# Order of the vector engine's closing operations in the second attention stage

A Trainium2 kernel in raw Bass, reviewed for correctness before it was run.

## The reference

~~~python
import numpy as np
import jax
import jax.numpy as jnp
def _softmax(x, axis=-1):
    return jax.nn.softmax(x, axis=axis)
def _gelu(x):
    return jax.nn.gelu(x, approximate=True)
def _silu(x):
    return jax.nn.silu(x)
def _sigmoid(x):
    return jax.nn.sigmoid(x)
def _layernorm(x, axis=-1, eps=1e-05):
    m = jnp.mean(x, axis=axis, keepdims=True)
    v = jnp.var(x, axis=axis, keepdims=True)
    return (x - m) / jnp.sqrt(v + eps)
def _scatter_add(tgt, idx, src, axis=0):
    return tgt.at[idx].add(src)
def _segment_sum(src, seg, n):
    return jax.ops.segment_sum(src, seg, n)
kernel_name = 'mk_vit_tower_d1_tok_img512_r4_b00faf'
def setup_inputs(seed: int=0):
    np.random.seed(seed)
    _w = jnp.asarray
    def _rec_inputs():
        import jax
        import jax.numpy as jnp
        _rk = jax.random.key(seed)
        x = -0.000190493 + 0.999948 * jax.random.normal(jax.random.fold_in(_rk, 1), (128, 2, 104, 104), jnp.float32)
        return x
    x = _rec_inputs()
    def _L0_tok_setup():
        import jax, jax.numpy as jnp
        import numpy as np
        HP = 4
        PATCH = 8
        EPS = 1e-07
        def _shifts(x):
            h, w = (x.shape[2], x.shape[3])
            pad2 = ((0, 0), (0, 0))
            left_up = jnp.pad(x[:, :, HP:, :w - HP], pad2 + ((0, HP), (HP, 0)))
            right_up = jnp.pad(x[:, :, HP:, HP:], pad2 + ((0, HP), (0, HP)))
            left_down = jnp.pad(x[:, :, :h - HP, :w - HP], pad2 + ((HP, 0), (HP, 0)))
            right_down = jnp.pad(x[:, :, :h - HP, HP:], pad2 + ((HP, 0), (0, HP)))
            return (left_up, right_up, left_down, right_down)
        key = jax.random.key(seed)
        k1, k2, k3, k4 = jax.random.split(key, 4)
        B, C, S = (128, 2, 104)
        embed_dim = 128
        x = jax.random.normal(k1, (B, C, S, S), dtype=jnp.float32)
        gamma = 1.0 + 0.05 * jax.random.normal(k2, (10, S, S), dtype=jnp.float32)
        beta = 0.05 * jax.random.normal(k3, (10, S, S), dtype=jnp.float32)
        W = 0.02 * jax.random.normal(k4, (embed_dim, 10, PATCH, PATCH), dtype=jnp.float32)
        b = jnp.zeros((embed_dim,), dtype=jnp.float32)
        return {'x': x, 'gamma': gamma, 'beta': beta, 'W': W, 'b': b}
    _L0_tok_all = _L0_tok_setup()
    _L0_tok_in = {k: v for k, v in _L0_tok_all.items() if k in ('gamma', 'beta', 'W', 'b')}
    del _L0_tok_all
    def _L0_attn_setup():
        import jax, jax.numpy as jnp
        import numpy as np
        import math
        E = 128
        H = 8
        D = E // H
        C = 32
        NH = 5
        B, S = (4, 512)
        key = jax.random.key(seed)
        k0, k1, k2, k3 = jax.random.split(key, 4)
        x = jax.random.normal(k0, (B, S, E), jnp.float32)
        Wq = jax.random.normal(k1, (E, E), jnp.float32) * 0.02
        bq = jnp.zeros((E,), jnp.float32)
        Wv = jax.random.normal(k2, (E, E), jnp.float32) * 0.02
        bv = jnp.zeros((E,), jnp.float32)
        hyperplanes = jax.random.normal(k3, (D + 1, NH), jnp.float32)
        return {'x': x, 'Wq': Wq, 'bq': bq, 'Wv': Wv, 'bv': bv, 'hyperplanes': hyperplanes}
    _L0_attn_all = _L0_attn_setup()
    _L0_attn_in = {k: v for k, v in _L0_attn_all.items() if k in ('Wq', 'bq', 'Wv', 'bv', 'hyperplanes')}
    del _L0_attn_all
    def _L0_ffn_setup():
        import jax, jax.numpy as jnp
        import numpy as np
        B, S, D, H, E = (4, 512, 128, 8, 8)
        FF = 4 * D
        HD = D // H
        EPS = 1e-05
        def _layernorm(x, g, b):
            mu = jnp.mean(x, axis=-1, keepdims=True)
            var = jnp.mean((x - mu) ** 2, axis=-1, keepdims=True)
            return (x - mu) * jax.lax.rsqrt(var + EPS) * g + b
        key = jax.random.key(seed)
        ks = jax.random.split(key, 16)
        s = 0.02
        return {'x': jax.random.normal(ks[0], (B, S, D), dtype=jnp.float32), 'ln1_g': jnp.ones((D,), jnp.float32), 'ln1_b': jnp.zeros((D,), jnp.float32), 'Wq': jax.random.normal(ks[1], (D, D), jnp.float32) * s, 'bq': jnp.zeros((D,), jnp.float32), 'Wk': jax.random.normal(ks[2], (D, D), jnp.float32) * s, 'bk': jnp.zeros((D,), jnp.float32), 'Wv': jax.random.normal(ks[3], (D, D), jnp.float32) * s, 'bv': jnp.zeros((D,), jnp.float32), 'Wo': jax.random.normal(ks[4], (D, D), jnp.float32) * s, 'bo': jnp.zeros((D,), jnp.float32), 'gate_W': jax.random.normal(ks[5], (D, E), jnp.float32) * s, 'gate_b': jnp.zeros((E,), jnp.float32), 'W1': jax.random.normal(ks[6], (E, D, FF), jnp.float32) * s, 'b1': jnp.zeros((E, FF), jnp.float32), 'W2': jax.random.normal(ks[7], (E, FF, D), jnp.float32) * s, 'b2': jnp.zeros((E, D), jnp.float32)}
    _L0_ffn_all = _L0_ffn_setup()
    _L0_ffn_in = {k: v for k, v in _L0_ffn_all.items() if k in ('ln1_g', 'ln1_b', 'Wq', 'bq', 'Wk', 'bk', 'Wv', 'bv', 'Wo', 'bo', 'gate_W', 'gate_b', 'W1', 'b1', 'W2', 'b2')}
    del _L0_ffn_all
    return {'x': x, 'L0_tok_gamma': _L0_tok_in['gamma'], 'L0_tok_beta': _L0_tok_in['beta'], 'L0_tok_W': _L0_tok_in['W'], 'L0_tok_b': _L0_tok_in['b'], 'L0_attn_Wq': _L0_attn_in['Wq'], 'L0_attn_bq': _L0_attn_in['bq'], 'L0_attn_Wv': _L0_attn_in['Wv'], 'L0_attn_bv': _L0_attn_in['bv'], 'L0_attn_hyperplanes': _L0_attn_in['hyperplanes'], 'L0_ffn_ln1_g': _L0_ffn_in['ln1_g'], 'L0_ffn_ln1_b': _L0_ffn_in['ln1_b'], 'L0_ffn_Wq': _L0_ffn_in['Wq'], 'L0_ffn_bq': _L0_ffn_in['bq'], 'L0_ffn_Wk': _L0_ffn_in['Wk'], 'L0_ffn_bk': _L0_ffn_in['bk'], 'L0_ffn_Wv': _L0_ffn_in['Wv'], 'L0_ffn_bv': _L0_ffn_in['bv'], 'L0_ffn_Wo': _L0_ffn_in['Wo'], 'L0_ffn_bo': _L0_ffn_in['bo'], 'L0_ffn_gate_W': _L0_ffn_in['gate_W'], 'L0_ffn_gate_b': _L0_ffn_in['gate_b'], 'L0_ffn_W1': _L0_ffn_in['W1'], 'L0_ffn_b1': _L0_ffn_in['b1'], 'L0_ffn_W2': _L0_ffn_in['W2'], 'L0_ffn_b2': _L0_ffn_in['b2']}
def reference(x, L0_tok_gamma, L0_tok_beta, L0_tok_W, L0_tok_b, L0_attn_Wq, L0_attn_bq, L0_attn_Wv, L0_attn_bv, L0_attn_hyperplanes, L0_ffn_ln1_g, L0_ffn_ln1_b, L0_ffn_Wq, L0_ffn_bq, L0_ffn_Wk, L0_ffn_bk, L0_ffn_Wv, L0_ffn_bv, L0_ffn_Wo, L0_ffn_bo, L0_ffn_gate_W, L0_ffn_gate_b, L0_ffn_W1, L0_ffn_b1, L0_ffn_W2, L0_ffn_b2):
    import jax
    import jax.numpy as jnp
    def _L0_tok_ref(x, gamma, beta, W, b):
        import jax, jax.numpy as jnp
        import numpy as np
        HP = 4
        PATCH = 8
        EPS = 1e-07
        def _shifts(x):
            h, w = (x.shape[2], x.shape[3])
            pad2 = ((0, 0), (0, 0))
            left_up = jnp.pad(x[:, :, HP:, :w - HP], pad2 + ((0, HP), (HP, 0)))
            right_up = jnp.pad(x[:, :, HP:, HP:], pad2 + ((0, HP), (0, HP)))
            left_down = jnp.pad(x[:, :, :h - HP, :w - HP], pad2 + ((HP, 0), (HP, 0)))
            right_down = jnp.pad(x[:, :, :h - HP, HP:], pad2 + ((HP, 0), (0, HP)))
            return (left_up, right_up, left_down, right_down)
        lu, ru, ld, rd = _shifts(x)
        concat = jnp.concatenate((x, lu, ru, ld, rd), axis=1)
        mean = jnp.mean(concat, axis=(1, 2, 3), keepdims=True)
        var = jnp.var(concat, axis=(1, 2, 3), keepdims=True)
        normed = (concat - mean) * jax.lax.rsqrt(var + EPS)
        normed = normed * gamma[None] + beta[None]
        y = jax.lax.conv_general_dilated(normed, W, window_strides=(PATCH, PATCH), padding='VALID', dimension_numbers=('NCHW', 'OIHW', 'NCHW'))
        y = y + b[None, :, None, None]
        B, E = (y.shape[0], y.shape[1])
        y = y.reshape(B, E, -1).transpose(0, 2, 1)
        return y
    def _L0_attn_ref(x, Wq, bq, Wv, bv, hyperplanes):
        import jax, jax.numpy as jnp
        import numpy as np
        import math
        E = 128
        H = 8
        D = E // H
        C = 32
        NH = 5
        B, S = (4, 512)
        b_, s_, e_ = x.shape
        q = (x @ Wq + bq).reshape(b_, s_, H, D)
        v = (x @ Wv + bv).reshape(b_, s_, H, D)
        qa = jnp.concatenate([q, jnp.ones((b_, s_, H, 1), q.dtype)], axis=-1)
        proj = jnp.einsum('bshe,ey->bshy', qa, hyperplanes)
        bits = (proj >= 0).astype(jnp.int32)
        buckets = jnp.einsum('bshy,y->bsh', bits, 2 ** jnp.arange(NH, dtype=jnp.int32))
        bkt = jnp.transpose(buckets, (0, 2, 1))
        qh = jnp.transpose(q, (0, 2, 1, 3))
        vh = jnp.transpose(v, (0, 2, 1, 3))
        scores = jnp.einsum('bhid,bhjd->bhij', qh, qh) / math.sqrt(E)
        same = (bkt[:, :, :, None] == bkt[:, :, None, :]).astype(scores.dtype)
        att = jax.nn.softmax(scores * (C - 2.0 + same), axis=-1)
        out = jnp.einsum('bhij,bhjd->bhid', att, vh)
        return jnp.transpose(out, (0, 2, 1, 3)).reshape(b_, s_, e_)
    def _L0_ffn_ref(x, ln1_g, ln1_b, Wq, bq, Wk, bk, Wv, bv, Wo, bo, gate_W, gate_b, W1, b1, W2, b2):
        import jax, jax.numpy as jnp
        import numpy as np
        B, S, D, H, E = (4, 512, 128, 8, 8)
        FF = 4 * D
        HD = D // H
        EPS = 1e-05
        def _layernorm(x, g, b):
            mu = jnp.mean(x, axis=-1, keepdims=True)
            var = jnp.mean((x - mu) ** 2, axis=-1, keepdims=True)
            return (x - mu) * jax.lax.rsqrt(var + EPS) * g + b
        b, s, d = x.shape
        q = (x @ Wq + bq).reshape(b, s, H, HD)
        k = (x @ Wk + bk).reshape(b, s, H, HD)
        v = (x @ Wv + bv).reshape(b, s, H, HD)
        scores = jnp.einsum('bqhd,bkhd->bhqk', q, k) / jnp.sqrt(jnp.float32(HD))
        attn = jax.nn.softmax(scores, axis=-1)
        o = jnp.einsum('bhqk,bkhd->bqhd', attn, v).reshape(b, s, d) @ Wo + bo
        h = _layernorm(x + o, ln1_g, ln1_b)
        t = h.reshape(b * s, d)
        probs = jax.nn.softmax(t @ gate_W + gate_b, axis=-1)
        idx = jnp.argmax(probs, axis=-1)
        gw = jnp.max(probs, axis=-1)
        hid = jax.nn.gelu(jnp.einsum('nd,edf->enf', t, W1) + b1[:, None, :])
        out_all = jnp.einsum('enf,efd->end', hid, W2) + b2[:, None, :]
        onehot = jax.nn.one_hot(idx, E, dtype=t.dtype)
        out = jnp.einsum('ne,end->nd', onehot, out_all)
        out = out * gw[:, None]
        return out.reshape(b, s, d)
    h = _L0_tok_ref(x, L0_tok_gamma, L0_tok_beta, L0_tok_W, L0_tok_b)
    h = h + _L0_attn_ref(_layernorm(h, axis=-1), L0_attn_Wq, L0_attn_bq, L0_attn_Wv, L0_attn_bv, L0_attn_hyperplanes)
    h = h + _L0_ffn_ref(_layernorm(h, axis=-1), L0_ffn_ln1_g, L0_ffn_ln1_b, L0_ffn_Wq, L0_ffn_bq, L0_ffn_Wk, L0_ffn_bk, L0_ffn_Wv, L0_ffn_bv, L0_ffn_Wo, L0_ffn_bo, L0_ffn_gate_W, L0_ffn_gate_b, L0_ffn_W1, L0_ffn_b1, L0_ffn_W2, L0_ffn_b2)
    return h
_drawn_inputs = setup_inputs
def setup_inputs(seed=0):
    import zlib
    import numpy as np
    out = dict(_drawn_inputs(seed))
    spreads = {'L0_tok_b': (0.0, 0.1),
     'L0_attn_bq': (0.0, 0.585),
     'L0_attn_bv': (0.0, 0.1),
     'L0_ffn_ln1_g': (1.0, 0.6),
     'L0_ffn_ln1_b': (0.0, 0.648),
     'L0_ffn_bq': (0.0, 0.8),
     'L0_ffn_bk': (0.0, 0.8),
     'L0_ffn_bv': (0.0, 0.8),
     'L0_ffn_bo': (0.0, 0.785),
     'L0_ffn_gate_b': (0.0, 0.1),
     'L0_ffn_b1': (0.0, 0.8),
     'L0_ffn_b2': (0.0, 0.1)}
    factors = {'L0_attn_hyperplanes': 8.0,
     'L0_ffn_Wq': 8.0,
     'L0_ffn_Wk': 8.0,
     'L0_ffn_Wv': 8.0,
     'L0_ffn_Wo': 8.0,
     'L0_ffn_W1': 2.902,
     'L0_ffn_W2': 2.667}
    for name, (base, spread) in spreads.items():
        noise = np.random.default_rng([zlib.crc32(name.encode()), seed]).standard_normal(out[name].shape)
        drawn = base * np.exp(spread * noise) if base else spread * noise
        out[name] = jnp.asarray(drawn.astype(out[name].dtype))
    for name, factor in factors.items():
        out[name] = (out[name] * factor).astype(out[name].dtype)
    return out
~~~

## The kernel before

This version deadlocked:

~~~text
DeadlockException: Deadlock detected!
simulate(): machine quiescent with 21 timeline(s) still parked — deadlock:
  core 0 I-10060: parked on SemWait { wait: SyncWait { sync_type: semaphore, id: 200, ant_name: Some("att_den"), wait_mode: sem_ge_imm, wait_value: Some(64), wait_reg: None }, receive_overhead_ns: 11 }
  core 0 I-10477: parked on SemWait { wait: SyncWait { sync_type: semaphore, id: 213, ant_name: Some("att_tn2"), wait_mode: sem_ge_imm, wait_value: Some(63), wait_reg: None }, receive_overhead_ns: 8 }
  core 0 I-5864: parked on SemWait { wait: SyncWait { sync_type: semaphore, id: 176, ant_name: Some("att_tt"), wait_mode: sem_ge_imm, wait_value: Some(63), wait_reg: None }, receive_overhead_ns: 0 }
  core 0 I-7774: parked on DeviceAcquire { device: Engine { engine: PE, component: WAIT_STAGE }, role: OTHER, parts: DeviceParts { mask: 65535, mode: 0 } }
  core 0 I-7774: parked on SemWait { wait: SyncWait { sync_type: semaphore, id: 213, ant_name: Some("att_tn2"), wait_mode: sem_ge_imm, wait_value: Some(63), wait_reg: None }, receive_overhead_ns: 29 }
  core 0 I-7775: parked on DeviceAcquire { device: Engine { engine: PE, component: WAIT_STAGE }, role: OTHER, parts: DeviceParts { mask: 65535, mode: 0 } }
  core 0 I-7777: parked on DeviceAcquire { device: Engine { engine: PE, component: WAIT_STAGE }, role: OTHER, parts: DeviceParts { mask: 65535, mode: 0 } }
[cut]
~~~

Parts that the change does not touch are left out, as marked.

~~~python
from contextlib import ExitStack
import concourse.bass as bass
import numpy as np
from concourse import mybir
F32 = mybir.dt.float32
BF16 = mybir.dt.bfloat16
I32 = mybir.dt.int32
U32 = mybir.dt.uint32
ALU = mybir.AluOpType
ACT = mybir.ActivationFunctionType
AX = mybir.AxisListType
IMG, CH, SIDE, HP, PATCH = 128, 2, 104, 4, 8
GRID = SIDE // PATCH
T = GRID * GRID
NBLK = GRID + 1
E = 128
H, D = 8, 16
SRC = 5
PAIRS = IMG // 2
N2 = 2 * T
TP = 192
REM = T - 128
NT = IMG * T
TILES = NT // 128
NE, FF = 8, 512
SLOTS = TILES + NE - 1
CT = 13
NC = TILES // CT
EPS_TOK, EPS_LN = 1e-7, 1e-5
# ... lines 30 to 48 left out
RSQRT_OPS = 11
def hold(pool, passed):
    pool.sem_inc(passed, 1)
class Names:
    def __init__(self, nc, ctx, stage):
        self.nc, self.ctx, self.stage, self.sems = nc, ctx, stage, {}
    def sem(self, name):
        if name not in self.sems:
            self.sems[name] = self.ctx.enter_context(self.nc.semaphore(f"{self.stage}_{name}"))
# ... lines 58 to 64 left out
    def sb(self, name, shape, dt=F32):
        return self.ctx.enter_context(self.nc.sbuf_tensor(f"{self.stage}_{name}", shape, dt))
    def ps(self, name, shape, dt=F32):
        return self.ctx.enter_context(self.nc.psum_tensor(f"{self.stage}_{name}", shape, dt))
def patch_tokens(nc, hT, ident, ximg, xblk, xpatch, gam, bet, wtok, btok, rows_dram):
    NCH = 8
    RC = CH * SIDE // NCH
    NALL = 2 * SRC * SIDE * SIDE
    INN = SIDE - 2 * HP
    WSUM = CH * (2 * SIDE * SIDE + 2 * INN * SIDE + INN * INN)
    with ExitStack() as ctx:
# ... lines 76 to 187 left out
        NW = 4
        ring = xi[:, :, :].rearrange("p a b -> p (a b)")
        XB = NBLK * IMG
        XP = GRID * IMG
# ... lines 192 to 198 left out
        NB = 5
# ... lines 200 to 274 left out
PARTS = 3
Q_OF = (0, 0, 1, 1, 0, 2)
K_OF = (0, 1, 0, 1, 2, 0)
KQ = len(Q_OF) * D
KB = KQ + D
UNITS = 8
def attention(nc, hT, ident, mats, weights, cols, scratch, lsh, tT_dram):
    stage = "lsh" if lsh else "att"
    scale = 1.0 / float(np.sqrt(E)) if lsh else 0.25
    NSIDE = 1 if lsh else 2
    NP = PARTS + 1 if lsh else 2 * PARTS
    LOADS = (2 * len(Q_OF) + 2) if lsh else 2 * len(Q_OF)
    with ExitStack() as ctx:
# ... lines 288 to 290 left out
        wv = n.sb("wv", [128, E])
        wk = n.sb("wk", [128, E]) if not lsh else None
        wo = n.sb("wo", [128, E]) if not lsh else None
        hyp = n.sb("hyp", [128, E]) if lsh else None
        col = n.sb("col", [128, 8])
# ... lines 296 to 302 left out
        NXH = 2 if lsh else 4
        xh = [n.sb(f"xh{p}", [128, N2]) for p in range(NXH)]
        qf = n.sb("qf", [128, N2])
        kf = n.sb("kf", [128, N2]) if not lsh else None
        rst = n.sb("rst", [128, N2])
        att = n.sb("att", [128, N2])
# ... lines 309 to 323 left out
        rec = n.sb("rec", [128, N2])
        if not lsh:
            oh, yy, cent2, sqr2, nrm2, tt = (n.sb(x, [128, N2]) for x in ("oh", "yy", "cent2", "sqr2", "nrm2", "tt"))
            var2, rstd2 = (n.sb(x, [128, 4]) for x in ("var2", "rstd2"))
        g0, g1 = n.ps("g0", [128, 512]), n.ps("g1", [128, 512])
        ps_s = [n.ps("s0", [128, 512])]
        ps_f = n.ps("f", [128, 512]) if lsh else None
        if not lsh:
            ps_s.append(n.ps("s1", [128, 512]))
        NS = len(ps_s)
        ps_tm, ps_tr = n.ps("tm", [128, 512]), n.ps("tr", [128, 512])
        ps_o = [n.ps(f"o{g}", [128, 512]) for g in range(2)]
        CONST = len(weights) + 4
# ... lines 337 to 350 left out
        UNROLL = 2 if lsh else 4
        def pairs(eng, head, step):
            head()
            step(0, 0, 0)
            step(1, 1, 0)
            with eng.Fori(0, (PAIRS - 4) // UNROLL) as it:
                for k in range(UNROLL):
                    step(it * UNROLL + (2 + k), (2 + k) % 4, it * (UNROLL // 2) + (2 + k) // 2)
            step(PAIRS - 2, (PAIRS - 2) % 4, (PAIRS - 2) // 2)
            step(PAIRS - 1, (PAIRS - 1) % 4, (PAIRS - 1) // 2)
        def is_last(i, k):
            return isinstance(i, int) and i + k >= PAIRS
        def first(i):
            return isinstance(i, int) and i == 0
        with nc.Block() as block:
            @block.sync
            def _(sp):
# ... lines 368 to 393 left out
                def step(i, m, half):
                    if not is_last(i, 2):
                        stack(i + 2, m % 2)
                    if not lsh and not first(i) and not first(i - 1):
                        sp.wait_ge(sem("tt"), i - 1)
                        sp.dma_start(tT_dram[:, bass.ds((i - 2) * N2, N2)], tt[:]).then_inc(sem("out"), 16)
                pairs(sp, head, step)
                if not lsh:
                    for i in (PAIRS - 2, PAIRS - 1):
                        sp.wait_ge(sem("tt"), i + 1)
                        sp.dma_start(tT_dram[:, i * N2:(i + 1) * N2], tt[:]).then_inc(sem("out"), 16)
                    sp.wait_ge(sem("out"), 16 * PAIRS)
            @block.tensor
            def _(pe):
# ... lines 408 to 541 left out
                def step(i, m, half):
                    par = m % 2
                    next_step()
                    have_a, have_v = not is_last(i, 2), not is_last(i, 1)
                    for u in range(UNITS):
                        if u < 6:
# ... lines 548 to 550 left out
                        if u > 0:
                            weighted(i, par, u - 1)
                        elif not first(i):
                            weighted(i - 1, 1 - par, UNITS - 1)
                        transposes(i, u)
                        later = not lsh and not first(i)
                        if u == 0 and have_a:
                            mean(i, 0 if lsh else 1)
                        if u == 1 and not first(i):
                            finish(i)
                        if u == 2 and have_a:
# ... lines 562 to 583 left out
                pairs(pe, head, step)
                weighted(PAIRS - 1, 1, UNITS - 1)
                next_step()
                finish(PAIRS)
                if not lsh:
                    for k in range(4):
                        output(PAIRS, k)
            @block.scalar
            def _(act):
# ... lines 593 to 604 left out
                        last = fn(prob[u % 2][:, x * T:(x + 1) * T], src[:, x * T:(x + 1) * T], ACT.Exp,
                                  bias=nm[u % 2][:, x:x + 1], scale=scale)
                    last.then_inc(sem("exp"), 1)
                def rest_keys(i, u):
                    n_u = i * UNITS + u
                    act.wait_ge(sem("t"), n_u + 1)
                    after(act, sem("pv"), n_u - 1)
                    fn(ptr[u % 2][0:REM, :], ps_tr[0:REM, 0:2 * TP], ACT.Copy).then_inc(sem("tr_read"), 1)
                def square(i):
                    act.wait_ge(sem("cent"), i + 3)
                    after(act, sem("var"), i + 2)
                    fn(sqr[:], cent[:], ACT.Square).then_inc(sem("sq"), 1)
                def with_bias(i, dst, g, bias, name, done):
                    act.wait_ge(sem(name), i + 3)
                    parts_made(act, i + 2)
                    fn(dst[:], g[:, 0:N2], ACT.Identity, bias=col[:, bias:bias + 1]).then_inc(sem(done), 1)
                def v_copy(i, par, im, g):
                    act.wait_ge(sem("v"), 2 * i + 3 + im)
                    if im == 0:
                        after(act, sem("pv"), UNITS * i)
                    fn(vm[par][:, im, :, 0:D], g[:, 0:E].rearrange("p (h d) -> p h d", d=D), ACT.Copy)
                    fn(vr[par][0:REM, im, :, 0:D], g[0:REM, E:2 * E].rearrange("p (h d) -> p h d", d=D),
                       ACT.Copy).then_inc(sem("v_copied"), 1)
                def head():
                    consts(act)
                    for a in (-2, -1):
                        square(a)
                        with_bias(a, qf, g1, 0, "q", "qf")
                        if lsh:
                            with_bias(a, prj, g0, 1, "pr", "prc")
                        else:
                            with_bias(a, kf, g0, 1, "k", "kf")
                    v_copy(-1, 0, 0, g1)
                    v_copy(-1, 0, 1, g0)
                    if lsh:
                        factors(0, 0)
                        factors(0, 1)
                def step(i, m, half):
                    have_a, have_v = not is_last(i, 2), not is_last(i, 1)
                    for u in range(UNITS):
                        exponentials(i, u)
                        if lsh and u < 6:
                            factors(i, u + 2)
                        elif lsh and have_v:
                            factors(i + 1, u - 6)
                        if u == 0 and not first(i):
                            outputs(i)
                        if u == 2 and have_a:
                            square(i)
                        if u == 5 and have_a:
                            with_bias(i, qf, g1, 0, "q", "qf")
                        if u == 6 and have_v:
                            v_copy(i, (m + 1) % 2, 0, g0)
                        if u == 6 and have_a:
                            if lsh:
                                with_bias(i, prj, g1, 1, "pr", "prc")
                            else:
                                with_bias(i, kf, g1, 1, "k", "kf")
                        if u == 6 and not lsh and not first(i):
                            square2(i)
                        if u == 7 and have_v:
                            v_copy(i, (m + 1) % 2, 1, g0 if lsh else g1)
                        rest_keys(i, u)
                def outputs(i):
                    act.wait_ge(sem("pv"), UNITS * i)
                    after(act, sem("den"), i - 1)
                    fn(osb[:, 1, :], ps_o[1][:, 0:N2], ACT.Copy).then_inc(sem("o1"), 1)
                def square2(i):
                    act.wait_ge(sem("cent2"), i)
                    after(act, sem("var2"), i - 1)
                    fn(sqr2[:], cent2[:], ACT.Square).then_inc(sem("sq2"), 1)
                pairs(act, head, step)
                outputs(PAIRS)
                if not lsh:
                    square2(PAIRS)
            @block.vector
            def _(dve):
                def row_max(i, u):
                    n_u = i * UNITS + u
                    dve.wait_ge(sem("s"), n_u + 1)
                    if lsh:
                        dve.wait_ge(sem("f_read"), n_u + 1)
                        after(dve, sem("exp"), n_u - 1)
                        nc.vector.scalar_tensor_tensor(scr[u % 2][:], fac[u % 2][:], 30.0, ps_s[0][:, 0:3 * T],
                                                       ALU.max, ALU.mult).then_inc(sem("scr"), 1)
                        dve.wait_ge(sem("scr"), n_u + 1)
                    src = scr[u % 2] if lsh else ps_s[u % NS]
                    nc.vector.tensor_reduce(mx[u % 2][:], src[:, 0:3 * T].rearrange("p (x t) -> p x t", t=T),
                                            AX.X, ALU.max).then_inc(sem("mx"), 1)
                    dve.wait_ge(sem("mx"), n_u + 1)
                    after(dve, sem("exp"), n_u - 1)
                    nc.vector.tensor_scalar(nm[u % 2][:], mx[u % 2][:], -scale, None, ALU.mult).then_inc(sem("nm"), 1)
                def main_keys(i, u):
                    n_u = i * UNITS + u
                    dve.wait_ge(sem("t"), n_u + 1)
                    after(dve, sem("pv"), n_u - 1)
                    nc.vector.tensor_copy(ptm[u % 2][:], ps_tm[:, 0:2 * TP]).then_inc(sem("tm_read"), 1)
                def center(i, g):
                    dve.wait_ge(sem("mean"), i + 3)
                    after(dve, sem("sq"), i + 2)
                    after(dve, sem("xh"), i + 2)
                    nc.vector.tensor_tensor(cent[:], h_of(i + 2), g[:, 0:N2], ALU.subtract).then_inc(sem("cent"), 1)
                def deviation(i, g, v, y, ready, copied, spread_done, done, nth):
                    dve.wait_ge(sem(ready), nth + 1)
                    nc.vector.tensor_scalar(v[:], g[:, 0:4], EPS_LN, None, ALU.add).then_inc(sem(copied), 1)
                    dve.wait_ge(sem(copied), nth + 1)
                    after(dve, sem(spread_done), nth)
                    rsqrt(nc, dve, sem(done), nth * RSQRT_OPS, v[:], y[:], nwt[:], nbits[:])
                def normal(i, m, g):
                    dve.wait_ge(sem("rbc"), i + 3)
                    dve.wait_ge(sem("cent"), i + 3)
                    if not first(i + 2):
                        after(dve, sem("v"), 2 * (i + 3 - NXH))
                        if not lsh:
                            after(dve, sem("yy"), i + 3 - NXH)
                            after(dve, sem("k"), i + 3 - NXH)
                        after(dve, sem("q"), i + 3 - NXH)
                    nc.vector.tensor_tensor(xh[(m + 2) % NXH][:], cent[:], g[:, 0:N2], ALU.mult).then_inc(sem("xh"), 1)
                def outputs(i):
                    dve.wait_ge(sem("pv"), UNITS * i)
                    after(dve, sem("den"), i - 1)
                    nc.vector.tensor_copy(osb[:, 0, :], ps_o[0][:, 0:N2]).then_inc(sem("o0"), 1)
                def divide(i):
                    dve.wait_ge(sem("den"), i)
                    after(dve, sem("tn"), i - 1)
                    nc.vector.reciprocal(rec[:], g1[:, 0:N2]).then_inc(sem("rec"), 1)
                    dve.wait_ge(sem("rec"), i)
                    dve.wait_ge(sem("num"), i)
                    if not lsh:
                        after(dve, sem("oh"), i - 1)
                    nc.vector.tensor_tensor(att[:], g0[:, 0:N2], rec[:], ALU.mult).then_inc(sem("tn"), 1)
                    if lsh:
                        dve.wait_ge(sem("tn"), i)
                        nc.vector.scalar_tensor_tensor(h_of(i - 1), att[:], col[:, 2:3], h_of(i - 1),
                                                       ALU.add, ALU.add).then_inc(sem("hnew"), 1)
                def residual(i, m):
                    dve.wait_ge(sem("wo"), i)
                    after(dve, sem("mean2"), i - 1)
                    after(dve, sem("cent2"), i - 1)
                    nc.vector.scalar_tensor_tensor(yy[:], g0[:, 0:N2], col[:, 3:4], xh[(m + 3) % 4][:],
                                                   ALU.add, ALU.add).then_inc(sem("yy"), 1)
                def center2(i):
                    dve.wait_ge(sem("mean2"), i)
                    dve.wait_ge(sem("yy"), i)
                    after(dve, sem("sq2"), i - 1)
                    after(dve, sem("tn2"), i - 1)
                    nc.vector.tensor_tensor(cent2[:], yy[:], g0[:, 0:N2], ALU.subtract).then_inc(sem("cent2"), 1)
                def normal2(i):
                    dve.wait_ge(sem("rbc2"), i)
                    dve.wait_ge(sem("cent2"), i)
                    after(dve, sem("tt"), i - 1)
                    nc.vector.tensor_tensor(nrm2[:], cent2[:], g0[:, 0:N2], ALU.mult).then_inc(sem("tn2"), 1)
                gm = g0 if lsh else g1
                def head():
                    for b in [parts, *vm, *vr, *ptr]:
                        nc.vector.memset(b[:], 0.0)
                    nc.vector.memset(ptm[0][:], 0.0)
                    if lsh:
                        for b in kb:
                            nc.vector.memset(b[:], 0.0)
                    last = nc.vector.memset(ptm[1][:], 0.0).then_inc(sem("zdone"), 1)
                    dve.wait_ge(sem("zdone"), 1)
                    for b in (*vm, *vr):
                        last = nc.vector.memset(b[:, :, :, D:D + 1], 1.0)
                    last.then_inc(sem("zero"), 1)
                    consts(dve)
                    for a in (-2, -1):
                        center(a, g0)
                        deviation(a, g1, var, rstd, "var", "vcp", "rbc", "rs", a + 2)
                        normal(a, a, g0)
                    row_max(0, 0)
                def step(i, m, half):
                    have_a, have_v = not is_last(i, 2), not is_last(i, 1)
                    for u in range(UNITS):
                        if u < 7:
                            row_max(i, u + 1)
                        elif have_v:
                            row_max(i + 1, 0)
                        later = not lsh and not first(i)
                        if u == 0 and not first(i):
                            outputs(i)
                        if u == 0 and later and not first(i - 1):
                            normal2(i - 1)
                        if u == 1 and have_a:
                            center(i, gm)
                        if u == 2 and not first(i):
                            divide(i)
                        if u == 3 and have_a:
                            deviation(i, g1, var, rstd, "var", "vcp", "rbc", "rs", i + 2)
                        if u == 4 and have_a:
                            normal(i, m, gm)
                        if u == 4 and later:
                            residual(i, m)
                        if u == 5 and later:
                            center2(i)
                        if u == 7 and later:
                            deviation(i, g0, var2, rstd2, "var2", "vcp2", "rbc2", "rs2", i - 1)
                        main_keys(i, u)
                pairs(dve, head, step)
                outputs(PAIRS)
                divide(PAIRS)
                if lsh:
                    dve.wait_ge(sem("hnew"), PAIRS)
                else:
                    normal2(PAIRS - 1)
                    residual(PAIRS, PAIRS % 4)
                    center2(PAIRS)
                    deviation(PAIRS, g0, var2, rstd2, "var2", "vcp2", "rbc2", "rs2", PAIRS - 1)
                    normal2(PAIRS)
            @block.gpsimd
            def _(pool):
                def split(i, src, ready, base, k):
                    pool.wait_ge(sem(ready), i + 3)
                    after(pool, sem("store"), 16 * (i + 2))
                    hold(pool, sem("pass"))
                    hi, mid, low = (both(parts[:, base + p, :]) for p in range(3))
                    n_s = (i + 2) * NSIDE * 4 + 4 * k
                    nc.gpsimd.tensor_copy(hi, two(src[:])).then_inc(sem("split"), 1)
                    pool.wait_ge(sem("split"), n_s + 1)
                    nc.gpsimd.tensor_tensor(two(rst[:]), two(src[:]), hi, ALU.subtract).then_inc(sem("split"), 1)
                    pool.wait_ge(sem("split"), n_s + 2)
                    hold(pool, sem("pass"))
                    nc.gpsimd.tensor_copy(mid, two(rst[:])).then_inc(sem("split"), 1)
                    pool.wait_ge(sem("split"), n_s + 3)
                    last = nc.gpsimd.tensor_tensor(low, two(rst[:]), mid, ALU.subtract)
                    last.then_inc(sem("split"), 1)
                    pool.wait_ge(sem("split"), n_s + 4)
                def make_parts(i):
                    split(i, qf, "qf", 0, 0)
                    if lsh:
                        pool.wait_ge(sem("prc"), i + 3)
                        hold(pool, sem("pass"))
                        nc.gpsimd.tensor_scalar(both(parts[:, PARTS, :]), two(prj[:]), 0.0, 0.5,
                                                ALU.is_ge, ALU.subtract).then_inc(sem("parts"), 1)
                    else:
                        split(i, kf, "kf", PARTS, 1)
                def head():
                    consts(pool)
                    for a in (-2, -1):
                        make_parts(a)
                def step(i, m, half):
                    if not lsh and not first(i):
                        if not first(i - 1):
                            affine(i - 1)
                        v_bias(i)
                    if not is_last(i, 2):
                        make_parts(i)
                def v_bias(i):
                    pool.wait_ge(sem("tn"), i)
                    after(pool, sem("wo"), i - 1)
                    hold(pool, sem("pass"))
                    nc.gpsimd.tensor_scalar(oh[:], att[:], col[:, 2:3], None, ALU.add).then_inc(sem("oh"), 1)
                def affine(i):
                    pool.wait_ge(sem("tn2"), i)
                    after(pool, sem("out"), 16 * (i - 1))
                    hold(pool, sem("pass"))
                    nc.gpsimd.tensor_scalar(tt[:], nrm2[:], col[:, 4:5], col[:, 5:6], ALU.mult,
                                            ALU.add).then_inc(sem("tt"), 1)
                pairs(pool, head, step)
                if not lsh:
                    affine(PAIRS - 1)
                    v_bias(PAIRS)
                    affine(PAIRS)
        n.clear()
def chunks(eng, step):
    for k in range(3):
        step(k, k % 2, k // 2)
    with eng.Fori(0, (NC - 3) // 2) as it:
        for p in range(2):
            step(it * 2 + (p + 3), 1 - p, it + (p + 1))
def route(nc, hT, ident, tT_dram, t_dram, sorted_dram, gate_w, gate_b, prefix_w, logit, dest, best, tile_expert):
    with ExitStack() as ctx:
        n = Names(nc, ctx, "route")
        sem = n.sem
        gw = n.sb("gw", [128, NE])
        gb = n.sb("gb", [128, NE])
        upper = n.sb("upper", [128, 128])
        ones = n.sb("ones", [128, 128])
        tc = [n.sb(f"tc{p}", [128, CT * 128]) for p in range(2)]
        tok = [n.sb(f"tok{p}", [128, CT, 128]) for p in range(2)]
        zeros = n.sb("zeros", [128, 8 * 128])
        ps_l = [n.ps(f"l{p}", [128, 512]) for p in range(2)]
        ps_t = [n.ps(f"t{p}", [128, 512]) for p in range(2)]
        hot = n.sb("hot", [128, TILES, NE])
        rank = n.sb("rank", [128, TILES, NE])
        count = n.sb("count", [128, TILES, NE])
        cum = n.sb("cum", [128, NE, TILES])
        top = n.sb("top", [128, TILES])
        work = n.sb("work", [128, TILES, NE])
        pick = n.sb("pick", [128, TILES])
        idx_e = n.sb("idx_e", [128, NE])
        tot = n.sb("tot", [128, NE])
        tot_i = n.sb("tot_i", [128, NE], I32)
        tiles = n.sb("tiles", [128, NE])
        ends = n.sb("ends", [128, NE])
        starts = n.sb("starts", [128, NE])
        slot_no = n.sb("slot_no", [1, SLOTS])
        acc = [n.sb(f"acc{p}", [1, SLOTS]) for p in range(2)]
        with nc.Block() as block:
            @block.sync
            def _(sp):
                for dst, src in ((gw, gate_w), (gb, gate_b), (upper, prefix_w)):
                    sp.dma_start(dst[:], src).then_inc(sem("const"), 16)
                sp.wait_ge(sem("zeros"), 1)
                for k in range(SLOTS // 8):
                    sp.dma_start(sorted_dram[k * 1024:(k + 1) * 1024, :].rearrange("(p r) e -> p (r e)", r=8),
                                 zeros[:]).then_inc(sem("cleared"), 16)
                def load(k, p):
                    after(sp, sem("turned"), (k - 1) * CT)
                    sp.dma_start(tc[p][:], tT_dram[:, bass.ds(k * (CT * 128), CT * 128)]).then_inc(sem(f"load{p}"), 16)
                def store(k, p):
                    sp.wait_ge(sem("tok"), (k + 1) * CT)
                    sp.dma_start(t_dram[bass.ds(k * (CT * 128), CT * 128), :].rearrange("(c p) e -> p c e", p=128),
                                 tok[p][:]).then_inc(sem(f"store{p}"), 16)
                load(0, 0)
                for k in range(2):
                    load(k + 1, 1 - k)
                    store(k, k)
                with sp.Fori(0, (NC - 3) // 2) as it:
                    for p in range(2):
                        load(it * 2 + (p + 3), 1 - p)
                        store(it * 2 + (p + 2), p)
                store(NC - 1, 0)
                sp.wait_ge(sem("store0"), 16 * ((NC + 1) // 2))
                sp.wait_ge(sem("store1"), 16 * (NC // 2))
                sp.wait_ge(sem("cleared"), 16 * (SLOTS // 8))
            @block.tensor
            def _(pe):
                pe.wait_ge(sem("const"), 48)
                def chunk(k, p, half):
                    pe.wait_ge(sem(f"load{p}"), 16 * (half + 1))
                    after(pe, sem("logit"), k - 1)
                    for c in range(CT):
                        x = tc[p][:, c * 128:(c + 1) * 128]
                        nc.tensor.matmul(ps_l[p][:, c * NE:(c + 1) * NE], x, gw[:], start=True,
                                         stop=True).then_inc(sem("gate"), 1)
                        after(pe, sem("tok"), k * CT + (c - 1))
                        nc.tensor.transpose(ps_t[(p * CT + c) % 2][:, 0:128], x, ident[:]).then_inc(sem("turned"), 1)
                chunks(pe, chunk)
            @block.vector
            def _(dve):
                nc.vector.memset(ones[:], 1.0)
                nc.vector.memset(zeros[:], 0.0).then_inc(sem("zeros"), 1)
                dve.wait_ge(sem("const"), 48)
                def chunk(k, p, half):
                    after(dve, sem(f"store{p}"), 16 * half)
                    for c in range(CT):
                        dve.wait_ge(sem("turned"), k * CT + (c + 1))
                        nc.vector.tensor_copy(tok[p][:, c, :], ps_t[(p * CT + c) % 2][:, 0:128]).then_inc(sem("tok"), 1)
                    dve.wait_ge(sem("gate"), (k + 1) * CT)
                    nc.vector.tensor_tensor(logit[:, bass.ds(k * CT, CT), :],
                                            ps_l[p][:, 0:CT * NE].rearrange("p (c e) -> p c e", e=NE),
                                            gb[:, :].rearrange("p (o e) -> p o e", o=1).broadcast_to([128, CT, NE]),
                                            ALU.add).then_inc(sem("logit"), 1)
                chunks(dve, chunk)
        def per_token(x):
            return x.rearrange("p (c o) -> p c o", o=1).broadcast_to([128, TILES, NE])
        def per_expert(x):
            return x.rearrange("p (o e) -> p o e", o=1).broadcast_to([128, TILES, NE])
        with nc.Block() as block:
            @block.gpsimd
            def _(pool):
                nc.gpsimd.iota(idx_e[:], pattern=[[1, NE]], base=-NE, channel_multiplier=0,
                               allow_small_or_imprecise_dtypes=True)
                nc.gpsimd.iota(slot_no[:], pattern=[[1, SLOTS]], base=0, channel_multiplier=0,
                               allow_small_or_imprecise_dtypes=True).then_inc(sem("iota"), 1)
            @block.scalar
            def _(act):
                act.wait_ge(sem("shifted"), 1)
                nc.scalar.activation(work[:], work[:], ACT.Exp).then_inc(sem("gate_exp"), 1)
            @block.tensor
            def _(pe):
                pe.wait_ge(sem("hot"), 1)
                flat = hot[:, :, :].rearrange("p c e -> p (c e)")
                W = TILES * NE
                for k in range(0, W, 512):
                    w = min(512, W - k)
                    b = k // 512
                    if b:
                        pe.wait_ge(sem("cnt"), b)
                    nc.tensor.matmul(ps_l[0][:, 0:w], upper[:], flat[:, k:k + w], start=True, stop=True)
                    nc.tensor.matmul(ps_l[1][:, 0:w], ones[:], flat[:, k:k + w], start=True,
                                     stop=True).then_inc(sem("ranked"), 1)
            @block.vector
            def _(dve):
                chain = [0]
                def link(ins):
                    chain[0] += 1
                    ins.then_inc(sem("chain"), 1)
                    dve.wait_ge(sem("chain"), chain[0])
                tt_, ts_ = nc.vector.tensor_tensor, nc.vector.tensor_scalar
                link(nc.vector.tensor_reduce(top[:], logit[:], AX.X, ALU.max))
                link(tt_(work[:], logit[:], per_token(top[:]), ALU.subtract))
                dve.wait_ge(sem("iota"), 1)
                link(ts_(hot[:], work[:], 0.0, None, ALU.is_equal))
                link(tt_(hot[:], hot[:], per_expert(idx_e[:]), ALU.mult))
                link(nc.vector.tensor_reduce(pick[:], hot[:], AX.X, ALU.min))
                nc.vector.tensor_copy(rank[:], per_expert(idx_e[:])).then_inc(sem("shifted"), 1)
                dve.wait_ge(sem("shifted"), 1)
                tt_(hot[:], rank[:], per_token(pick[:]), ALU.is_equal).then_inc(sem("hot"), 1)
                dve.wait_ge(sem("gate_exp"), 1)
                link(nc.vector.tensor_reduce(top[:], work[:], AX.X, ALU.add))
                link(nc.vector.reciprocal(best[:], top[:]))
                dve.wait_ge(sem("hot"), 1)
                W = TILES * NE
# ... lines 1010 to 1063 left out
def experts(nc, ident, sorted_dram, y_dram, w1, b1, w2, b2, tile_expert):
    FC = FF // 128
# ... lines 1066 to 1252 left out
def tower(nc, a, out):
    scratch = nc.dram_tensor("qk_parts", [2, 2 * PARTS, 128, 2 * TP], BF16).ap()
    rows_dram = nc.dram_tensor("tok_rows", [2, T, E], F32).ap()
    tT_dram = nc.dram_tensor("t_features", [E, NT], F32).ap()
    t_dram = nc.dram_tensor("t_tokens", [NT, E], F32).ap()
    sorted_dram = nc.dram_tensor("t_sorted", [SLOTS * 128, E], F32).ap()
    y_dram = nc.dram_tensor("y_sorted", [SLOTS * 128, E], F32).ap()
    with ExitStack() as ctx:
        hT = ctx.enter_context(nc.sbuf_tensor("hT", [128, NT], F32))
        ident = ctx.enter_context(nc.sbuf_tensor("ident", [128, 128], F32))
        ld = ctx.enter_context(nc.semaphore("ident_loaded"))
# ... lines 1264 to 1274 left out
        with ExitStack() as tail:
            dest = tail.enter_context(nc.sbuf_tensor("dest", [128, TILES], U32))
            best = tail.enter_context(nc.sbuf_tensor("best", [128, TILES], F32))
            tile_expert = tail.enter_context(nc.sbuf_tensor("tile_expert", [1, SLOTS], I32))
            logit = tail.enter_context(nc.sbuf_tensor("logit", [128, TILES, NE], F32))
# ... lines 1280 to 1326 left out
def kernel(**inputs):
# ... lines 1328 to 1331 left out
    args = {k: nc.dram_tensor("in_" + k, z.shape, mybir.dt.from_np(z.dtype), kind="ExternalInput").ap()
            for k, z in arrays.items()}
    out = nc.dram_tensor("out", (NT, E), F32, kind="ExternalOutput").ap()
# ... lines 1335 to 1338 left out
~~~

## The change

The feed-forward block's attention is software-pipelined: the final scaling of the layer norm, `normal2(i - 1)`, runs at the start of step i, before `divide(i)`. The epilogue after the loop should follow the same order, so that the PSUM bank `g0` is drained before the tensor engine's `finish(PAIRS)` refills it. The edit puts `normal2(PAIRS - 1)` between `outputs(PAIRS)` and `divide(PAIRS)` when `lsh` is false and leaves the hash-attention stage as it was.

~~~diff
--- before.py
+++ after.py
@@ -801,13 +801,14 @@
                             deviation(i, g0, var2, rstd2, "var2", "vcp2", "rbc2", "rs2", i - 1)
                         main_keys(i, u)
                 pairs(dve, head, step)
                 outputs(PAIRS)
+                if not lsh:
+                    normal2(PAIRS - 1)
                 divide(PAIRS)
                 if lsh:
                     dve.wait_ge(sem("hnew"), PAIRS)
                 else:
-                    normal2(PAIRS - 1)
                     residual(PAIRS, PAIRS % 4)
                     center2(PAIRS)
                     deviation(PAIRS, g0, var2, rstd2, "var2", "vcp2", "rbc2", "rs2", PAIRS - 1)
                     normal2(PAIRS)
~~~

## The check

The check is the build for the chip, then a run in the instruction-level simulator with its race detector on. The run must end, and the outputs must be finite and agree with the reference within bounds. The ways it can end:

A. it passes
B. a data race: two accesses to the same memory (SBUF, PSUM or DRAM) that nothing orders, a PSUM bank conflict among them
C. a semaphore race: a wait that different increments can meet, or an increment or clear that is not ordered with a wait and can change what the wait sees
D. deadlock or hang: instructions wait on each other for ever, whether the build finds the cycle, the simulator stops, or the run times out
E. NaN or inf turns up in an output or on the way
F. wrong values: finite, but they differ from the reference by more than the check allows
G. a read of memory that was never written or still holds another tile's data, or an access out of bounds
H. the build refuses the kernel: no space, an operand or instruction that the hardware rules do not allow, or a check of the builder such as low-precision accumulation
I. the chip stops the program with an error

## The review, before the run

**What the old report says.** DVE waits for `den` >= 64, which is the first wait of `divide(64)`. PE and the pool engine wait for `tn2` >= 63, and SP waits for `tt` >= 63. Only `normal2(63)` raises `tn2` to 63, and it stood behind `divide(64)` in the DVE stream. PE's wait fits `finish(64)`, which must not overwrite `g0` before `normal2(63)` has read it. The cycle was therefore DVE to PE to DVE, with pool and SP behind it.

**Does the loop have the new order?** Yes. At u == 0 a step runs `outputs(i)` then `normal2(i - 1)`, and `divide(i)` follows at u == 2. The epilogue now matches this for i = 64.

**Waits of the moved call.**
- `rbc2` >= 63: `output(i, 3)` should produce it in PE step 63. It sits in hidden lines, but the PE tail issues only `output(PAIRS, k)`, and PE had already got past step 63 to the `tn2` wait.
- `cent2` >= 63: `center2(63)` ran at u == 5 of step 63.
- `tt` >= 62: `affine(62)` is in pool step 63 and needs `out` >= 16*61, which the SP loop supplies.

**Rest of the tail, counted.**
- `tn2` = 63 frees `finish(64)`. The old DVE was already past `outputs(64)`. The ACT tail's `outputs(64)` needs only `pv` >= 512 and `den` >= 63.
- `divide(64)` needs `den` and `num` 64, `tn` 63 and `oh` 63. `v_bias(63)` gave the last in pool step 63.
- The pool tail runs `affine(63)` with `tn2` 63 and `out` >= 16*62. SP steps 2 to 63 store pairs 0 to 61, exactly 62 stores. Then `v_bias(64)` has `tn` 64 and `wo` 63.
- `output(64, 0)` gives `wo` 64, and `residual(64, 0)` reads `xh[3]`. Pair 63 was written there by `normal(61, 1)`, index (1+2)%4 = 3.
- `center2(64)` needs `mean2` 64, `yy` 64, `sq2` 63 and `tn2` 63. ACT's `square2(64)` follows with `cent2` 64 and `var2` 63.
- `deviation` with nth = 63 needs `var2` 64 and `rbc2` 63. Then `normal2(64)` needs `rbc2` 64 and `tt` 63.
- `affine(64)` needs `out` >= 16*63. SP's tail waits for `tt` 63 and 64, then `out` >= 16*64. Every count closes.

**Buffers and banks.**
- `nrm2` is overwritten only after `tt` i-1, so `affine` has read it.
- `cent2` is rewritten after `sq2` and `tn2`. `yy` is rewritten after `mean2` and `cent2`.
- `tt` is a single buffer, but `after(pool, sem("out"), 16 * (i - 1))` keeps one store in flight, so `out` carries no mixed increments.
- `normal2(63)` reads `g0` while PE is held at `tn2`. By the Trainium skill's page on PSUM, two engines on one bank and quadrant collide, so this wait matters; it is now met in the right order.
- `outputs(64)` on DVE reads `ps_o[0]` and on ACT `ps_o[1]`, which are separate banks.
- `nwt` and `nbits` are reused by back-to-back deviations, as in steps 62 and 63 already. The `rbc2` wait separates them.

**Other stage and numerics.** With `lsh` true the emitted code is unchanged, and that stage had already finished before the old hang. No arithmetic, shape or dtype changes.

**Least trust.** The hidden bodies of `finish` and `output` when called with 64. A wait such as `v_copied` >= 2*(i+1) would ask for 130, while only 128 increments exist. The hash stage already completes `finish(PAIRS)`, and step 63 passed `output(63, k)` without a next pair. Both suggest that no such wait sits in those bodies. The att-only `output(64, k)` calls and the stages after attention were not reached by the old run.

Chances: A 78%, B 4%, C 3%, D 8%, E 1%, F 4%, G 1%, H 0.5%, I 0.5%.

Forecast: A

## The result

The version passed the check.

## Why

**What the earlier run fixes.** In the old vector stream, `outputs(PAIRS)` came first, then `divide(PAIRS)`, then `normal2(PAIRS - 1)`. `divide(64)` opens with `dve.wait_ge(sem("den"), i)`, and the report shows `att_den` parked at 64. In the tensor stream, the tail runs `weighted(PAIRS - 1, 1, UNITS - 1)`, `next_step()`, `finish(PAIRS)`, then the `output(PAIRS, k)` calls. The report shows `att_tn2` parked at 63 on an instruction that also waits for the PE wait stage.

The loop runs `normal2(i - 1)` for i = 2 to 63, so it raises `tn2` to 62. The 63rd increment belonged to `normal2(63)`, which stood behind the parked `divide(64)`. The vector engine waited for the tensor engine's sums, and the tensor engine waited for a read that the vector engine had queued later. The pool engine's `affine(63)` and the sync engine's `sp.wait_ge(sem("tt"), i + 1)` at 63 hung behind them.

**Why the new order ends.** `normal2(63)` now precedes `divide(64)`. It needs `rbc2` and `cent2` at 63 and `tt` at 62. `center2(63)` ran in step 63, and `affine(62)` ran in the pool's step 63. Nothing in the visible part of that list depends on `divide(64)` or on a call behind it. This edit is the only difference between the two versions, so the two runs decide the matter.

**Bank `g0`.** `normal2` reads the spread from `g0[:, 0:N2]`, and `divide` later reads the numerator from the same columns. The tensor engine's wait on `tn2` keeps the new numerator from landing on the old spread. Deleting that wait instead of moving the read would also have broken the cycle, but `normal2(63)` would still have stood behind `divide(64)`, which waits for `num` at 64, so it would have read the new numerator in `g0` in place of the spread. That variant was not run.

**Counts at the end.** 62 + 2 calls give `tn2` = 64, which `affine(64)` needs. Had the edit left the old `normal2(PAIRS - 1)` in place as well, the second call would have raised `tn2` to 64 before `normal2(64)` had written `nrm2`, and `affine(64)` could have passed early (not run).

**Buffers in the tail.**
- `nrm2` is rewritten only after `after(dve, sem("tt"), i - 1)`.
- `cent2` is rewritten after `sq2` and `tn2` reach i-1.
- `tt` is rewritten only after `after(pool, sem("out"), 16 * (i - 1))`.
- `residual(PAIRS, PAIRS % 4)` reads `xh[3]`, which `normal(61, 1)` wrote for pair 63.

**The guard.** `cent2` and `nrm2` are created only under `if not lsh:`. A bare `normal2(PAIRS - 1)` before `divide(PAIRS)` would use names that the hash stage never binds, so tracing would fail (not run).

**What stays open.** The bodies of `finish`, `output` and `after` are left out. That the `tn2` wait sits in `finish(64)` is inferred from the tail order and the wait value. The pass does not say how close the outputs are to the bounds.

## On a chip

The simulator pass does not settle timing or activation accuracy on silicon. The ScalarE page of the Trainium skill measures `Exp` off by up to 165 ULP on trn2, and nothing shown says whether the simulator reproduces those tables or whether a near-tie in the expert choice would flip.

## The review in hindsight

The forecast was right. The deciding step was to put the two streams side by side: "Only `normal2(63)` raises `tn2` to 63, and it stood behind `divide(64)` in the DVE stream." The review then checked the moved call's own waits, and carried the counts through to `out` >= 16*64 instead of stopping at the first freed wait.

It also compared the epilogue with the loop body, where `normal2(i - 1)` at u == 0 precedes `divide(i)` at u == 2. That comparison alone would have pointed at the misplaced call in the earlier version before any run, though the tensor engine's wait that turns it into a deadlock sits in hidden lines.

The place named as least trusted, the hidden `finish` and `output` called with 64, was a fair reserve, and the pass closed it. The statement that `output(i, 3)` "should produce" `rbc2` remains an inference from hidden lines, and the review marked it as such.

## What to carry to other kernels

When a software-pipelined loop is drained by hand, compare each engine's epilogue order with the order in the loop body. A late read of a shared PSUM bank must stand, in its engine's stream, before any wait that can be met only after the bank's next writer has got past its own wait for that read; here that was `den`, whose sums are read from `g1`, not `g0`. After moving such a call, count its semaphore over the loop and the tail, and follow every wait to the end of each stream.
